# A change to a kernel

A Trainium2 kernel in Tile for eight cores. Each change is traced through the code before it is run; then its result is given, and at the end why.

## The inputs

From the reference program:

~~~python
kernel_name = 'mk_metaformer_d1_conv_nhwc768_r4_41262d'
~~~

The reference program's inputs, by name, type and shape, before any split over the cores:

~~~text
x: bfloat16 [4, 32, 32, 192]
L0_conv_Wq: bfloat16 [192, 192]
L0_conv_bq: bfloat16 [192]
L0_conv_Wk: bfloat16 [192, 192]
L0_conv_bk: bfloat16 [192]
L0_conv_Wv: bfloat16 [192, 192]
L0_conv_bv: bfloat16 [192]
L0_conv_Wp: bfloat16 [192, 192]
L0_conv_bp: bfloat16 [192]
L0_conv_rel_h: bfloat16 [63, 16]
L0_conv_rel_w: bfloat16 [63, 16]
L0_ffn_w1: bfloat16 [768, 192]
L0_ffn_b1: bfloat16 [768]
L0_ffn_alpha_w1: bfloat16 [768]
L0_ffn_alpha_a1: bfloat16 [192]
L0_ffn_w2: bfloat16 [192, 768]
L0_ffn_b2: bfloat16 [192]
L0_ffn_alpha_w2: bfloat16 [192]
L0_ffn_alpha_a2: bfloat16 [768]
~~~

## The kernel

This version passes the check below.

~~~python
import concourse.bass as bass
from concourse import mybir
F32 = mybir.dt.float32
BF = mybir.dt.bfloat16
I8 = mybir.dt.int8
I32 = mybir.dt.int32
ACT = mybir.ActivationFunctionType
OP = mybir.AluOpType
AX = mybir.AxisListType
ET = mybir.EngineType
def input_shard_spec():
    return {"x": (("core_a", "core_b"), None, None, None)}
def win(ap, dims):
    return bass.AP(ap.tensor, ap.offset, [list(ap.ap[0])] + [list(d) for d in dims])
def kernel(tc, ins, outs):
    nc = tc.nc
    pe, dve, act, pool = nc.tensor, nc.vector, nc.scalar, nc.gpsimd
    from contextlib import ExitStack
    with ExitStack() as es:
        sb = es.enter_context(tc.tile_pool(name="sb", bufs=1))
        wk = es.enter_context(tc.tile_pool(name="wk", bufs=2))
        pp = es.enter_context(tc.tile_pool(name="pp", bufs=8))
        psS = es.enter_context(tc.tile_pool(name="psS", bufs=2, space=bass.MemoryType.PSUM))
        psM = es.enter_context(tc.tile_pool(name="psM", bufs=1, space=bass.MemoryType.PSUM))
        Mb = psM.tile([128, 512], F32, name="Mb")
        Obf = psM.tile([128, 512], F32, name="Ob")
        Ob = Obf[:, :].rearrange("p (i n) -> p i n", i=2)
        def S_tile(shape=(128, 3, 512), dt=F32):
            return psS.tile(list(shape), dt, name="S", tag="S")
        def M_view(rows, dt, *dims):
            n = 1
            for d in dims:
                n *= d
            v = Mb[0:rows, :] if dt == F32 else Mb[0:rows, :].bitcast(dt)
            names = "abc"[:len(dims)]
            return v[:, 0:n].rearrange(f"p ({' '.join(names)}) -> p {' '.join(names)}", **dict(zip(names, dims)))
        es.enter_context(tc.manual_schedule(engines={ET.PE, ET.Activation, ET.DVE}))
        xin = ins["x"].rearrange("b h w c -> (b h w) c")
        x = sb.tile([128, 8, 192], BF, name="x")
        xv = xin.rearrange("(p j) c -> p j c", j=8)
        nc.sync.dma_start(out=x[:, 0:4, :], in_=xv[:, 0:4, :])
        nc.scalar.dma_start(out=x[:, 4:8, :], in_=xv[:, 4:8, :])
        act.preload_act_table_set("natural_log_exp_and_others")
        def cload(name, shape, src, eng=nc.sync):
            t = sb.tile(shape, BF, name=name)
            eng.dma_start(out=t[:], in_=src)
            return t
        wq_s = cload("wq_s", [96, 2, 192], ins["L0_conv_Wq"].rearrange("(k p) n -> p k n", p=96))
        rel_s = sb.tile([63, 2, 16], BF, name="rel_s")
        nc.sync.dma_start(out=rel_s[:, 0, :], in_=ins["L0_conv_rel_w"][:, :])
        nc.sync.dma_start(out=rel_s[:, 1, :], in_=ins["L0_conv_rel_h"][:, :])
        wk_s = cload("wk_s", [96, 2, 192], ins["L0_conv_Wk"].rearrange("(k p) n -> p k n", p=96))
        ppid = nc.tensor.partition_id()
        phalf = pe.snap((ppid % 2) * 512)
        poff = pe.snap(16 - (ppid % 2) * 16)
        warm = sb.tile([128, 512], BF, name="warm")
        dve.memset(warm[:].bitcast(I32), 0)
        wqp = sb.tile([128, 2, 12, 32], BF, name="wqp")
        wkp = sb.tile([128, 2, 12, 32], BF, name="wkp")
        wv = sb.tile([128, 2, 192], BF, name="wv")
        dve.memset(wqp[:].bitcast(I32), 0)
        nc.sync.dma_start(out=wqp[96:97, 1, :, 0:16], in_=ins["L0_conv_bq"].rearrange("(o h c) -> o h c", o=1, c=16))
        nc.sync.dma_start(out=wv[0:96], in_=ins["L0_conv_Wv"].rearrange("(k p) n -> p k n", p=96))
        nc.sync.dma_start(out=wv[96:97, 1, :], in_=ins["L0_conv_bv"][None, :])
        io = sb.tile([128, 128], I32, name="io")
        pool.iota(io[:], [[1, 128]], base=128, channel_multiplier=-1)
        ioj = sb.tile([63, 63], I32, name="ioj")
        pool.iota(ioj[:], [[1, 63]], base=0, channel_multiplier=1)
        pool.memset(wkp[:].bitcast(I32), 0)
        rhw = sb.tile([63, 2, 4, 128], BF, name="rhw")
        pool.memset(rhw[:].bitcast(I32), 0)
        xnT = sb.tile([128, 2, 1024], BF, name="xnT")
        ident = sb.tile([128, 128], BF, name="ident")
        dve.tensor_single_scalar(ident[:], io[:], 128.0, OP.is_equal)
        j62 = sb.tile([63, 63], BF, name="j62")
        dve.tensor_single_scalar(j62[:], ioj[:], 62.0, OP.is_equal)
        io2 = sb.tile([128, 128], I32, name="io2")
        dve.tensor_single_scalar(io2[:], io[:], 31, OP.bitwise_and)
        i32t = sb.tile([128, 128], BF, name="i32t")
        dve.tensor_single_scalar(i32t[:], io2[:], 0.0, OP.is_equal)
        ohT = sb.tile([128, 32, 32], BF, name="ohT")
        dve.tensor_copy(ohT[:], i32t[:, 0:32].unsqueeze(2).to_broadcast([128, 32, 32]))
        eps6 = sb.tile([128, 1], F32, name="eps6")
        dve.memset(eps6[:], 1e-6)
        eps5 = sb.tile([128, 1], F32, name="eps5")
        dve.memset(eps5[:], 1e-5)
        pool.memset(xnT[96:97, 1, :].bitcast(I32), 0x3F803F80)
        spid = nc.sync.partition_id()
        shalf = spid % 2
        xo = sb.tile([128, 2, 2, 192], BF, name="xo")
        nc.sync.dma_start(out=xo[:], in_=xin[bass.ds(shalf * 512, 512), :].rearrange("(c p j) n -> p c j n", c=2, j=2))
        w1 = cload("w1", [128, 6, 192], ins["L0_ffn_w1"].rearrange("(p k) c -> p k c", k=6))
        w2 = cload("w2", [96, 2, 768], ins["L0_ffn_w2"].rearrange("(p k) n -> p k n", k=2))
        aw1 = cload("aw1", [128, 6], ins["L0_ffn_alpha_w1"].rearrange("(p k) -> p k", k=6))
        b1 = cload("b1", [128, 6], ins["L0_ffn_b1"].rearrange("(p k) -> p k", k=6))
        aw2 = cload("aw2", [96, 2], ins["L0_ffn_alpha_w2"].rearrange("(p k) -> p k", k=2))
        def bload(name, n):
            return cload(name, [128, n], ins[name][None, :].to_broadcast([128, n]))
        wp = sb.tile([128, 3, 192], BF, name="wp")
        pool.memset(wp[:].bitcast(I32), 0)
        for h in range(4):
            nc.sync.dma_start(out=wp[32 * h:32 * h + 16, :, :],
                              in_=ins["L0_conv_Wp"].rearrange("(g h c) n -> h c g n", h=4, c=16)[h])
        bp = bload("L0_conv_bp", 192)
        b2 = bload("L0_ffn_b2", 192)
        aw2b = bload("L0_ffn_alpha_w2", 192)
        aa1 = bload("L0_ffn_alpha_a1", 192)
        aa2 = bload("L0_ffn_alpha_a2", 768)
        def warmup(n, w=512):
            for i in range(n):
                pe.matmul(Obf[:, 0:w], lhsT=warm[:, 0:128], rhs=warm[:, 0:w], start=True, stop=True)
        warmup(10)
        for h in range(4):
            pool.tensor_copy(rhw[:, :, h, 32 * h:32 * h + 16], rel_s[:])
        pool.tensor_copy(wqp[0:96, :, :, 0:16], wq_s[:].rearrange("p k (h c) -> p k h c", c=16))
        pool.tensor_copy(wkp[0:96, :, :, 0:16], wk_s[:].rearrange("p k (h c) -> p k h c", c=16))
        trw = sb.tile([128, 4, 64], BF, name="trw")
        trh = sb.tile([128, 4, 48], BF, name="trh")
        wbw = sb.tile([128, 32, 128], BF, name="wbw")
        wbh = sb.tile([128, 16, 128], BF, name="wbh")
        def rel_tables():
            tw = Mb[:, 0:256].rearrange("p (h a) -> p h a", a=64)
            th = Mb[:, 256:448].rearrange("p (h a) -> p h a", a=48)
            for h in range(4):
                pe.matmul(tw[:, h, 0:63], lhsT=rhw[:, 0, h, :], rhs=j62[:], start=True, stop=True)
            for h in range(4):
                pe.matmul(th[:, h, 0:47], lhsT=rhw[:, 1, h, :], rhs=j62[:, bass.ds(poff, 47)], start=True, stop=True)
            act.copy(trh[:, :, 0:47], th[:, :, 0:47])
            act.copy(trw[:, :, 0:63], tw[:, :, 0:63])
            for h in range(4):
                pool.tensor_copy(wbh[:, :, 32 * h:32 * h + 32], win(trh[:, h, 0:1], [[1, 16], [1, 32]]))
        def rel_windows(h):
            dve.tensor_copy(wbw[:, :, 32 * h:32 * h + 32], win(trw[:, h, 0:1], [[1, 32], [1, 32]]))
        def ln_tiles(n, name):
            return (sb.tile([128, n, 6], F32, name="st" + name), sb.tile([128, n, 2], F32, name="mv" + name),
                    sb.tile([128, 3, n], F32, name="rn" + name))
        def ln_stats(L, src, js):
            for j in js:
                dve.bn_stats(L[0][:, j, :], src(j))
            for j in js:
                dve.bn_aggr(L[1][:, j, :], L[0][:, j:j + 1, :])
        def ln_rstd(L, eps):
            act.activation(L[2][:, 0], L[1][:, :, 1], ACT.Ln, bias=eps[:])
            act.activation(L[2][:, 1], L[2][:, 0], ACT.Exp, scale=-0.5)
        def ln_shift(L, extra=None):
            rs, nb = L[2][:, 1], L[2][:, 2]
            if extra is not None:
                dve.tensor_scalar(rs, rs, extra, None, OP.mult)
            dve.scalar_tensor_tensor(nb, L[1][:, :, 0], -1.0, rs, OP.mult, OP.mult)
            return rs, nb
        xn = sb.tile([128, 8, 192], BF, name="xn")
        xnTv = xnT[0:96].rearrange("c k (p j) -> c k j p", j=8)
        LA = [ln_tiles(4, f"a{q}") for q in range(2)]
        def norm_x(q, jj, eng):
            rs, nb = LA[q][2][:, 1], LA[q][2][:, 2]
            j = 4 * q + jj
            if eng is act:
                act.activation(xn[:, j, :], x[:, j, :], ACT.Identity, bias=nb[:, jj:jj + 1], scale=rs[:, jj:jj + 1])
            else:
                dve.tensor_scalar(xn[:, j, :], x[:, j, :], rs[:, jj:jj + 1], nb[:, jj:jj + 1], OP.mult, OP.add)
        def transpose_x(tp, q, jj):
            for k in range(2):
                pe.transpose(tp[:, k, jj, :], xn[:, 4 * q + jj, 96 * k:96 * k + 96], ident[:])
        ln_stats(LA[0], lambda j: x[:, j, :], range(4))
        ln_rstd(LA[0], eps6)
        rel_tables()
        ln_stats(LA[1], lambda j: x[:, 4 + j, :], range(2))
        ln_shift(LA[0])
        tp0 = S_tile([96, 2, 4, 128], BF)
        for jj in range(2):
            norm_x(0, jj, dve)
        norm_x(0, 3, act)
        ln_stats(LA[1], lambda j: x[:, 4 + j, :], range(2, 4))
        ln_rstd(LA[1], eps6)
        norm_x(0, 2, dve)
        ln_shift(LA[1])
        for jj in range(4):
            transpose_x(tp0, 0, jj)
            warmup(1)
        for jj in range(3):
            norm_x(1, jj, dve)
        norm_x(1, 3, act)
        rel_windows(0)
        rel_windows(1)
        tp1 = S_tile([96, 2, 4, 128], BF)
        act.copy(xnTv[:, 0, 0:4, :], tp0[:, 0])
        for jj in range(4):
            transpose_x(tp1, 1, jj)
            warmup(1)
        dve.tensor_copy(xnTv[:, 1, 0:4, :], tp0[:, 1])
        rel_windows(2)
        rel_windows(3)
        act.copy(xnTv[:, 0, 4:8, :], tp1[:, 0])
        dve.tensor_copy(xnTv[:, 1, 4:8, :], tp1[:, 1])
        KA = (96, 97)
        qg = sb.tile([128, 3, 512], BF, name="qg")
        kg = sb.tile([128, 3, 1024], BF, name="kg")
        vp = sb.tile([128, 8, 12, 32], BF, name="vp")
        qh = sb.tile([128, 3, 512], BF, name="qh")
        qw = sb.tile([128, 3, 512], BF, name="qw")
        pool.memset(vp[:, :, :, 16:32], 1.0)
        qga = qg[:].rearrange("p g (a w) -> p g a w", w=32)
        qwa = qw[:].rearrange("p g (a w) -> p g w a", w=32)
        def mm_q(ps, g):
            for k in range(2):
                pe.matmul(ps, lhsT=wqp[0:KA[k], k, 4 * g:4 * g + 4, :],
                          rhs=xnT[0:KA[k], k, bass.ds(phalf, 512)], start=k == 0, stop=k == 1)
        def mm_k(ps, g, i):
            for k in range(2):
                pe.matmul(ps, lhsT=wkp[0:96, k, 4 * g:4 * g + 4, :], rhs=xnT[0:96, k, 512 * i:512 * i + 512],
                          start=k == 0, stop=k == 1)
        def mm_h(ps, g):
            v = ps.rearrange("p (a w) -> p a w", w=32)
            for a in range(16):
                pe.matmul(v[:, a, :], lhsT=wbh[:, 15 - a, :], rhs=qga[:, g, a, :], start=True, stop=True)
        def mm_w(ps, g):
            v = ps.rearrange("p (w a) -> p w a", a=16)
            for w in range(32):
                pe.matmul(v[:, w, :], lhsT=wbw[:, 31 - w, :], rhs=qga[:, g, :, w], start=True, stop=True)
        def mm_v(ps, b):
            for i in range(2):
                for k in range(2):
                    pe.matmul(ps[:, 192 * i:192 * i + 192], lhsT=xnT[0:KA[k], k, 128 * (b + i):128 * (b + i) + 128],
                              rhs=wv[0:KA[k], k, :], start=k == 0, stop=k == 1)
        def out_w(g, ps):
            dve.tensor_copy(qwa[:, g], ps.rearrange("p (w a) -> p w a", a=16))
        def out_v(b, ps):
            dve.tensor_copy(vp[:, b:b + 2, :, 0:16], ps[:, 0:384].rearrange("p (b h c) -> p b h c", b=2, c=16))
        s0 = S_tile()
        s1 = S_tile()
        mm_q(s0[:, 0, :], 0)
        mm_k(s1[:, 0, :], 0, 0)
        mm_k(s1[:, 1, :], 0, 1)
        dve.tensor_copy(qg[:, 0], s0[:, 0])
        act.mul(kg[:, 0, 0:512], s1[:, 0], 0.25)
        mm_h(s0[:, 1, :], 0)
        mm_w(s0[:, 2, :], 0)
        act.copy(qh[:, 0], s0[:, 1])
        out_w(0, s0[:, 2])
        mm_v(s1[:, 2, :], 0)
        mm_v(Mb, 2)
        mm_v(Obf, 4)
        act.mul(kg[:, 0, 512:1024], s1[:, 1], 0.25)
        out_v(0, s1[:, 2])
        out_v(2, Mb)
        out_v(4, Obf)
        def job_q(g):
            mm_q(Mb[:, :], g)
            dve.tensor_copy(qg[:, g], Mb[:, :])
        def job_k(g, i):
            mm_k(Mb[:, :], g, i)
            dve.tensor_scalar(kg[:, g, 512 * i:512 * i + 512], Mb[:, :], 0.25, None, OP.mult)
        def job_h(g):
            mm_h(Mb, g)
            dve.tensor_copy(qh[:, g], Mb[:, :])
        def job_w(g):
            mm_w(Mb, g)
            out_w(g, Mb)
        def job_v(b):
            mm_v(Mb, b)
            out_v(b, Mb)
        W = {}
        def prep_scalars():
            a1 = sb.tile([128, 4], F32, name="a1")
            dve.tensor_reduce(a1[:, 0:1], aa1[:], AX.X, OP.add)
            dve.tensor_reduce(a1[:, 1:2], aa2[:], AX.X, OP.add)
            dve.tensor_scalar(a1[:, 0:1], a1[:, 0:1], 1.0 / 192, None, OP.mult)
            dve.tensor_scalar(a1[:, 1:2], a1[:, 1:2], 1.0 / 768, None, OP.mult)
            dve.reciprocal(a1[:, 2:4], a1[:, 0:2])
            a1m, a2m, W["ia1"], W["ia2"] = (a1[:, i:i + 1] for i in range(4))
            W["s1"] = sb.tile([128, 6], F32, name="s1")
            dve.tensor_scalar(W["s1"][:], aw1[:], a1m, None, OP.mult)
            W["b1"] = sb.tile([128, 6], F32, name="b1f")
            dve.tensor_copy(W["b1"][:], b1[:])
            W["gam"] = sb.tile([128, 192], F32, name="gam")
            dve.tensor_scalar(W["gam"][:], aw2b[:], a2m, None, OP.mult)
            lim = sb.tile([128, 4], F32, name="lim")
            dve.tensor_scalar(lim[:, 0:1], W["ia2"], 10.0, None, OP.mult)
            dve.tensor_scalar(lim[:, 1:2], W["ia2"], -10.0, None, OP.mult)
            dve.tensor_tensor(lim[:, 2:3], lim[:, 0:1], lim[:, 1:2], OP.max)
            dve.tensor_tensor(lim[:, 3:4], lim[:, 0:1], lim[:, 1:2], OP.min)
            dve.tensor_scalar(lim[:, 0:1], lim[:, 2:3], 7.0, None, OP.min)
            W["hi"] = lim[:, 0:1]
            lo8 = sb.tile([128, 1], I8, name="lo8")
            dve.tensor_scalar(lo8[:], lim[:, 3:4], -8.0, None, OP.max)
            dve.tensor_copy(lim[:, 1:2], lo8[:])
            W["lo"] = lim[:, 1:2]
            W["iaw1"] = sb.tile([128, 6], F32, name="iaw1")
            dve.reciprocal(W["iaw1"][:], aw1[:])
            W["iaw2"] = sb.tile([96, 2], F32, name="iaw2")
            dve.reciprocal(W["iaw2"][:], aw2[:])
            W["xr"] = sb.tile([128, 2, 2, 192], F32, name="xr")
            pool.tensor_tensor(W["xr"][:], xo[:], bp[:].unsqueeze(1).unsqueeze(1).to_broadcast([128, 2, 2, 192]), OP.add)
        w18 = sb.tile([128, 6, 192], I8, name="w18")
        wq1 = sb.tile([128, 6, 192], BF, name="wq1")
        w28 = sb.tile([96, 2, 768], I8, name="w28")
        wq2 = sb.tile([96, 2, 768], BF, name="wq2")
        wq1T = sb.tile([96, 2, 6, 128], BF, name="wq1T")
        wq2T = sb.tile([128, 6, 192], BF, name="wq2T")
        wq2v = wq2[:].rearrange("p c (h k) -> p c k h", k=6)
        wq2Tv = wq2T[:].rearrange("p k (d c) -> p c k d", c=2)
        def prep_w1(i):
            for k in (3 * i, 3 * i + 1, 3 * i + 2):
                dve.tensor_scalar(w18[:, k], w1[:, k], W["iaw1"][:, k:k + 1], None, OP.mult)
            dve.tensor_scalar(wq1[:, 3 * i:3 * i + 3], w18[:, 3 * i:3 * i + 3], 7.0, -8.0, OP.min, OP.max)
        def prep_w2(c):
            dve.tensor_scalar(w28[:, c], w2[:, c], W["iaw2"][:, c:c + 1], None, OP.mult)
            dve.tensor_scalar(wq2[:, c], w28[:, c], 7.0, -8.0, OP.min, OP.max)
        def job_w1t(c):
            m = M_view(96, BF, 6, 128)
            for k in range(6):
                pe.transpose(m[:, k, :], wq1[:, k, 96 * c:96 * c + 96], ident[:])
            dve.tensor_copy(wq1T[:, c], m)
        def job_w2t(c):
            m = M_view(128, BF, 6, 96)
            for k in range(6):
                pe.transpose(m[:, k, :], wq2v[:, c, k, :], ident[0:96, 0:96])
            dve.tensor_copy(wq2Tv[:, c], m)
        on = sb.tile([128, 3, 512], BF, name="on")
        onv = on[:].rearrange("p g (c t j) -> p g c j t", c=2, j=2)
        t_ = sb.tile([128, 2, 2, 192], F32, name="t_")
        tb = sb.tile([128, 2, 2, 192], F32, name="tb")
        xq8 = sb.tile([128, 2, 2, 192], I8, name="xq8")
        xq = sb.tile([128, 2, 2, 192], BF, name="xq")
        xqT = sb.tile([96, 2, 2, 256], BF, name="xqT")
        hq = sb.tile([128, 2, 6, 256], BF, name="hq")
        yo = sb.tile([128, 2, 2, 192], BF, name="yo")
        yf = sb.tile([128, 2, 2, 192], F32, name="yf")
        LB = [ln_tiles(2, f"b{c}") for c in range(2)]
        def tail_proj(c):
            m = M_view(128, F32, 2, 192)
            for j in range(2):
                for g in range(3):
                    pe.matmul(m[:, j], lhsT=onv[:, g, c, j, :], rhs=wp[:, g, :], start=g == 0, stop=g == 2)
            for j in range(2):
                dve.tensor_tensor(t_[:, c, j], m[:, j], W["xr"][:, c, j], OP.add)
            pool.tensor_tensor(tb[:, c], t_[:, c], b2[:].unsqueeze(1).to_broadcast([128, 2, 192]), OP.add)
            ln_stats(LB[c], lambda j: t_[:, c, j, :], range(2))
        def tail_rstd(c):
            ln_rstd(LB[c], eps5)
        def tail_quant(c):
            rs, nb = ln_shift(LB[c], W["ia1"])
            for j in range(2):
                dve.tensor_scalar(xq8[:, c, j], t_[:, c, j], rs[:, j:j + 1], nb[:, j:j + 1], OP.mult, OP.add)
                dve.tensor_scalar(xq[:, c, j], xq8[:, c, j], 7.0, -8.0, OP.min, OP.max)
        def tail_xqT(c):
            m = M_view(96, BF, 2, 2, 128)
            for j in range(2):
                for k in range(2):
                    pe.transpose(m[:, k, j, :], xq[:, c, j, 96 * k:96 * k + 96], ident[:])
            dve.tensor_copy(xqT[:, c].rearrange("p k (j t) -> p k j t", j=2), m)
        def tail_ffn1(c):
            s = S_tile([128, 6, 256])
            for k in range(6):
                for i in range(2):
                    pe.matmul(s[:, k, :], lhsT=wq1T[:, i, k, :], rhs=xqT[:, c, i], start=i == 0, stop=i == 1)
            act.preload_act_table_set("gelu_and_others")
            for k in range(6):
                gl = wk.tile([128, 256], F32, name="gl")
                act.activation(gl[:], s[:, k, :], ACT.Gelu, bias=W["b1"][:, k:k + 1], scale=W["s1"][:, k:k + 1])
                g8 = wk.tile([128, 256], I8, name="g8")
                dve.tensor_scalar(g8[:], gl[:], W["ia2"], W["hi"], OP.mult, OP.min)
                dve.tensor_scalar(hq[:, c, k], g8[:], W["lo"], None, OP.max)
            if c == 0:
                act.preload_act_table_set("natural_log_exp_and_others")
        def tail_ffn2(c):
            m = M_view(128, F32, 2, 192)
            for k in range(6):
                for j in range(2):
                    pe.matmul(m[:, j], lhsT=hq[:, c, k, 128 * j:128 * j + 128], rhs=wq2T[:, k, :],
                              start=k == 0 and j == 0, stop=k == 5 and j == 1)
            for j in range(2):
                dve.tensor_tensor(yf[:, c, j], m[:, j], W["gam"][:], OP.mult)
                dve.tensor_tensor(yo[:, c, j], yf[:, c, j], tb[:, c, j], OP.add)
        every = [sb.tile([128, 8, 384], BF, name=f"every{c}") for c in range(2)]
        ov = outs[0].rearrange("b h w c -> (b h w c)").rearrange("(r c p f) -> c p r f", r=8, c=2, p=128)
        def tail_gather(c):
            with tc.collective(replica_groups=[list(range(8))], shared_outs=[every[c][:]], sems=1) as cc:
                (recv,) = cc.sems
                cc.remote_dma_broadcast_einops(every[c][:], yo[:, c].rearrange("p j c -> p (j c)"), remote_sem=recv,
                                               repeat="R p f -> S p R f")
                cc.wait_inc(recv, 16, acquire=[every[c][:]])
            if c == 0:
                nc.sync.dma_start(out=ov[c], in_=every[c][:])
            else:
                nc.sync.dma_start(out=ov[c, :, 0:4], in_=every[c][:, 0:4])
                nc.scalar.dma_start(out=ov[c, :, 4:8], in_=every[c][:, 4:8])
        seq = [(c, g, b2_, h) for c in range(2) for g in range(3) for b2_ in range(4) for h in range(4)]
        tiles = [seq[3 * i:3 * i + 3] for i in range(32)]
        quads = [(c, g, b2_) for c in range(2) for g in range(3) for b2_ in range(4)]
        O, P = {}, {}
        def scores(t):
            s = S_tile()
            def each():
                for sub in range(2):
                    for i, (c, g, bb, h) in enumerate(tiles[t]):
                        yield (s[:, i, 256 * sub:256 * sub + 256], slice(32 * h, 32 * h + 32), g, 2 * bb + sub,
                               slice(256 * c, 256 * c + 256), sub)
            for o, r, g, b, q, sub in each():
                pe.matmul(o, lhsT=kg[r, g, 128 * b:128 * b + 128], rhs=qg[r, g, q], start=sub == 0, stop=False)
            for o, r, g, b, q, sub in each():
                pe.matmul(o, lhsT=ohT[r, 4 * b:4 * b + 4, :], rhs=qh[r, g, q],
                          start=False, stop=False)
            for o, r, g, b, q, sub in each():
                pe.matmul(o, lhsT=i32t[r, :], rhs=qw[r, g, q], start=False, stop=sub == 1)
            p = pp.tile([128, 3, 512], BF, name="P", tag="P")
            act.activation(p[:], s[:], ACT.Exp)
            for i, job in enumerate(tiles[t]):
                P[job] = p[:, i, :]
        def av(quad):
            c, g, bb = quad
            if bb == 0:
                O[c, g] = Ob[:, (3 * c + g) % 2, :]
            for sub in range(2):
                for h in range(4):
                    pe.matmul(O[c, g][32 * h:32 * h + 32], lhsT=vp[:, 2 * bb + sub, 4 * g + h, :],
                              rhs=P[c, g, bb, h][:, 256 * sub:256 * sub + 256],
                              start=bb == 0 and sub == 0, stop=bb == 3 and sub == 1)
            if bb == 3:
                normalise(c, g)
        def normalise(c, g):
            l = wk.tile([128, 256], F32, name="l")
            dve.stream_shuffle(l[:], O[c, g], [16] * 32)
            r = wk.tile([128, 256], F32, name="r")
            if (c, g) != (1, 2):
                dve.reciprocal(r[:], l[:])
            else:
                act.activation(r[:], l[:], ACT.Ln)
                act.activation(r[:], r[:], ACT.Exp, scale=-1.0)
            dve.tensor_tensor(on[:, g, 256 * c:256 * c + 256], O[c, g], r[:], OP.mult)
        plan = {
            0: [(job_v, 6)], 1: [(job_q, 1)], 2: [(job_k, 1, 0)], 3: [(job_w, 1)], 4: [(job_h, 1)], 5: [(job_k, 1, 1)],
            6: [(job_q, 2)], 7: [(job_k, 2, 0)], 8: [(job_w, 2)], 9: [(job_h, 2)], 10: [(job_k, 2, 1), (prep_scalars,)],
            11: [(prep_w1, 0)], 12: [(prep_w1, 1)], 13: [(job_w1t, 0), (prep_w2, 0)], 14: [(job_w1t, 1), (prep_w2, 1)],
            15: [(job_w2t, 0)], 16: [(job_w2t, 1)],
            21: [(tail_proj, 0)], 23: [(tail_rstd, 0), (tail_quant, 0)], 25: [(tail_xqT, 0)], 26: [(tail_ffn1, 0)],
            30: [(tail_ffn2, 0), (tail_gather, 0)],
        }
        nq = 0
        for t in range(32):
            scores(t)
            if t % 2 == 1:
                while nq < 24 and 4 * nq + 3 < 3 * (t - 1):
                    av(quads[nq])
                    nq += 1
            for f, *a in plan.get(t, ()):
                f(*a)
        while nq < 24:
            av(quads[nq])
            nq += 1
        tail_proj(1)
        tail_rstd(1)
        tail_quant(1)
        tail_xqT(1)
        tail_ffn1(1)
        tail_ffn2(1)
        tail_gather(1)
~~~

## The check

Each version is built for the chip and then run in the instruction-level simulator with its race detector on. The run must end, and the outputs must be finite and agree with the reference within bounds. A version can fail by a data race, a semaphore race, a deadlock, NaN or inf, wrong values, a read of memory that it has not written, or a refusal by the build. The simulator fills memory that was never written with NaN and refuses most reads of bytes that still belong to an earlier tile. Tile gives a tile its slot at its first write; tiles of one tag take their slots in the order in which the code first writes them, while other ready work may be reordered; a deadlock over slots is found when the kernel is built. The race detector takes semaphore waits and drains, with what follows from them, as order. Queue order serves between TensorE's matmuls and transposes, except in the row-tile case below; on another engine it does not order a compute instruction's write after an earlier compute instruction's read, whatever the distance. It also counts as data races, when nothing orders them, two engines on one PSUM bank and 32-partition quadrant, reads included; two matmuls from different row tiles of one tiling mode into one bank and quadrant; and two Pool instructions in which different Q7 cores both read or both write the same 16 partitions, the cores being counted from each operand's start partition. A wait on an engine's compute instruction covers its earlier compute instructions. Most reads of SBUF or PSUM bytes last written under another tensor's name are refused, padding included.

## Change 1, to the kernel above

~~~diff
--- before.py
+++ after.py
@@ -20,13 +20,9 @@
         sb = es.enter_context(tc.tile_pool(name="sb", bufs=1))
         wk = es.enter_context(tc.tile_pool(name="wk", bufs=2))
         pp = es.enter_context(tc.tile_pool(name="pp", bufs=8))
-        psS = es.enter_context(tc.tile_pool(name="psS", bufs=2, space=bass.MemoryType.PSUM))
         psM = es.enter_context(tc.tile_pool(name="psM", bufs=1, space=bass.MemoryType.PSUM))
         Mb = psM.tile([128, 512], F32, name="Mb")
-        Obf = psM.tile([128, 512], F32, name="Ob")
-        Ob = Obf[:, :].rearrange("p (i n) -> p i n", i=2)
-        def S_tile(shape=(128, 3, 512), dt=F32):
-            return psS.tile(list(shape), dt, name="S", tag="S")
+        Ob = psM.tile([128, 512], F32, name="Ob")
         def M_view(rows, dt, *dims):
             n = 1
             for d in dims:
@@ -59,9 +55,10 @@
         wkp = sb.tile([128, 2, 12, 32], BF, name="wkp")
         wv = sb.tile([128, 2, 192], BF, name="wv")
         dve.memset(wqp[:].bitcast(I32), 0)
-        nc.sync.dma_start(out=wqp[96:97, 1, :, 0:16], in_=ins["L0_conv_bq"].rearrange("(o h c) -> o h c", o=1, c=16))
+        nc.sync.dma_start(out=wqp[112:113, 1, :, 0:16], in_=ins["L0_conv_bq"].rearrange("(o h c) -> o h c", o=1, c=16))
+        dve.memset(wv[96:128, 1, :].bitcast(I32), 0)
         nc.sync.dma_start(out=wv[0:96], in_=ins["L0_conv_Wv"].rearrange("(k p) n -> p k n", p=96))
-        nc.sync.dma_start(out=wv[96:97, 1, :], in_=ins["L0_conv_bv"][None, :])
+        nc.sync.dma_start(out=wv[112:113, 1, :], in_=ins["L0_conv_bv"][None, :])
         io = sb.tile([128, 128], I32, name="io")
         pool.iota(io[:], [[1, 128]], base=128, channel_multiplier=-1)
         ioj = sb.tile([63, 63], I32, name="ioj")
@@ -78,13 +75,17 @@
         dve.tensor_single_scalar(io2[:], io[:], 31, OP.bitwise_and)
         i32t = sb.tile([128, 128], BF, name="i32t")
         dve.tensor_single_scalar(i32t[:], io2[:], 0.0, OP.is_equal)
-        ohT = sb.tile([128, 32, 32], BF, name="ohT")
-        dve.tensor_copy(ohT[:], i32t[:, 0:32].unsqueeze(2).to_broadcast([128, 32, 32]))
+        wbh = sb.tile([128, 32, 4, 32], BF, name="wbh")
+        idv = ident[:].rearrange("p (h c) -> p h c", c=32)[:, :, 0:16].unsqueeze(1).to_broadcast([128, 16, 4, 16])
+        dve.tensor_copy(wbh[:, 0:16, :, 0:16], idv)
+        e112 = sb.tile([128, 1], F32, name="e112")
+        dve.tensor_copy(e112[:], ident[:, 112:113])
+        xc = xnT[96:128, 1, :].rearrange("p (r a w) -> p r a w", r=2, a=16)
+        idk = ident[96:128, 96:112]
         eps6 = sb.tile([128, 1], F32, name="eps6")
         dve.memset(eps6[:], 1e-6)
         eps5 = sb.tile([128, 1], F32, name="eps5")
         dve.memset(eps5[:], 1e-5)
-        pool.memset(xnT[96:97, 1, :].bitcast(I32), 0x3F803F80)
         spid = nc.sync.partition_id()
         shalf = spid % 2
         xo = sb.tile([128, 2, 2, 192], BF, name="xo")
@@ -106,21 +107,27 @@
         aw2b = bload("L0_ffn_alpha_w2", 192)
         aa1 = bload("L0_ffn_alpha_a1", 192)
         aa2 = bload("L0_ffn_alpha_a2", 768)
+        psP = tc.tile_pool(name="psP", bufs=1, space=bass.MemoryType.PSUM)
+        pP = psP.__enter__()
+        def P_tile(i, shape=(128, 512), dt=F32):
+            return pP.tile(list(shape), dt, name=f"P{i}", tag=f"P{i}")
         def warmup(n, w=512):
             for i in range(n):
-                pe.matmul(Obf[:, 0:w], lhsT=warm[:, 0:128], rhs=warm[:, 0:w], start=True, stop=True)
+                pe.matmul(Ob[:, 0:w], lhsT=warm[:, 0:128], rhs=warm[:, 0:w], start=True, stop=True)
         warmup(10)
         for h in range(4):
             pool.tensor_copy(rhw[:, :, h, 32 * h:32 * h + 16], rel_s[:])
         pool.tensor_copy(wqp[0:96, :, :, 0:16], wq_s[:].rearrange("p k (h c) -> p k h c", c=16))
         pool.tensor_copy(wkp[0:96, :, :, 0:16], wk_s[:].rearrange("p k (h c) -> p k h c", c=16))
+        pool.tensor_scalar(wkp[96:128, 1, :, 16:32], idk.unsqueeze(1).to_broadcast([32, 12, 16]), 4.0, None, OP.mult)
+        pool.tensor_copy(wbh[:, 16:32, :, 0:16], idv)
         trw = sb.tile([128, 4, 64], BF, name="trw")
         trh = sb.tile([128, 4, 48], BF, name="trh")
         wbw = sb.tile([128, 32, 128], BF, name="wbw")
-        wbh = sb.tile([128, 16, 128], BF, name="wbh")
         def rel_tables():
-            tw = Mb[:, 0:256].rearrange("p (h a) -> p h a", a=64)
-            th = Mb[:, 256:448].rearrange("p (h a) -> p h a", a=48)
+            tt = P_tile(4)
+            tw = tt[:, 0:256].rearrange("p (h a) -> p h a", a=64)
+            th = tt[:, 256:448].rearrange("p (h a) -> p h a", a=48)
             for h in range(4):
                 pe.matmul(tw[:, h, 0:63], lhsT=rhw[:, 0, h, :], rhs=j62[:], start=True, stop=True)
             for h in range(4):
@@ -128,7 +135,7 @@
             act.copy(trh[:, :, 0:47], th[:, :, 0:47])
             act.copy(trw[:, :, 0:63], tw[:, :, 0:63])
             for h in range(4):
-                pool.tensor_copy(wbh[:, :, 32 * h:32 * h + 32], win(trh[:, h, 0:1], [[1, 16], [1, 32]]))
+                pool.tensor_copy(wbh[:, :, h, 16:32], win(trh[:, h, 0:1], [[1, 32], [1, 16]]))
         def rel_windows(h):
             dve.tensor_copy(wbw[:, :, 32 * h:32 * h + 32], win(trw[:, h, 0:1], [[1, 32], [1, 32]]))
         def ln_tiles(n, name):
@@ -160,43 +167,43 @@
                 dve.tensor_scalar(xn[:, j, :], x[:, j, :], rs[:, jj:jj + 1], nb[:, jj:jj + 1], OP.mult, OP.add)
         def transpose_x(tp, q, jj):
             for k in range(2):
-                pe.transpose(tp[:, k, jj, :], xn[:, 4 * q + jj, 96 * k:96 * k + 96], ident[:])
+                pe.transpose(tp[k][:, jj, :], xn[:, 4 * q + jj, 96 * k:96 * k + 96], ident[:])
         ln_stats(LA[0], lambda j: x[:, j, :], range(4))
+        dve.tensor_scalar(xc, idk.unsqueeze(1).unsqueeze(3).to_broadcast([32, 2, 16, 32]), e112[96:128, :], None, OP.add)
         ln_rstd(LA[0], eps6)
         rel_tables()
         ln_stats(LA[1], lambda j: x[:, 4 + j, :], range(2))
         ln_shift(LA[0])
-        tp0 = S_tile([96, 2, 4, 128], BF)
+        tp0 = [P_tile(i, (96, 4, 128), BF) for i in (0, 1)]
+        tp1 = [P_tile(i, (96, 4, 128), BF) for i in (2, 3)]
+        norm_x(0, 3, act)
         for jj in range(2):
             norm_x(0, jj, dve)
-        norm_x(0, 3, act)
         ln_stats(LA[1], lambda j: x[:, 4 + j, :], range(2, 4))
         ln_rstd(LA[1], eps6)
         norm_x(0, 2, dve)
         ln_shift(LA[1])
+        norm_x(1, 3, act)
         for jj in range(4):
             transpose_x(tp0, 0, jj)
             warmup(1)
         for jj in range(3):
             norm_x(1, jj, dve)
-        norm_x(1, 3, act)
+        act.copy(xnTv[:, 0, 0:4, :], tp0[0][:])
         rel_windows(0)
-        rel_windows(1)
-        tp1 = S_tile([96, 2, 4, 128], BF)
-        act.copy(xnTv[:, 0, 0:4, :], tp0[:, 0])
         for jj in range(4):
             transpose_x(tp1, 1, jj)
             warmup(1)
-        dve.tensor_copy(xnTv[:, 1, 0:4, :], tp0[:, 1])
+        dve.tensor_copy(xnTv[:, 1, 0:4, :], tp0[1][:])
+        act.copy(xnTv[:, 0, 4:8, :], tp1[0][:])
+        dve.tensor_copy(xnTv[:, 1, 4:8, :], tp1[1][:])
+        rel_windows(1)
         rel_windows(2)
-        rel_windows(3)
-        act.copy(xnTv[:, 0, 4:8, :], tp1[:, 0])
-        dve.tensor_copy(xnTv[:, 1, 4:8, :], tp1[:, 1])
-        KA = (96, 97)
+        KA = (96, 113)
         qg = sb.tile([128, 3, 512], BF, name="qg")
         kg = sb.tile([128, 3, 1024], BF, name="kg")
         vp = sb.tile([128, 8, 12, 32], BF, name="vp")
-        qh = sb.tile([128, 3, 512], BF, name="qh")
+        qh = [sb.tile([128, 3, 512], BF, name=f"qh{i}") for i in range(2)]
         qw = sb.tile([128, 3, 512], BF, name="qw")
         pool.memset(vp[:, :, :, 16:32], 1.0)
         qga = qg[:].rearrange("p g (a w) -> p g a w", w=32)
@@ -207,14 +214,14 @@
                           rhs=xnT[0:KA[k], k, bass.ds(phalf, 512)], start=k == 0, stop=k == 1)
         def mm_k(ps, g, i):
             for k in range(2):
-                pe.matmul(ps, lhsT=wkp[0:96, k, 4 * g:4 * g + 4, :], rhs=xnT[0:96, k, 512 * i:512 * i + 512],
+                pe.matmul(ps, lhsT=wkp[0:KA[k], k, 4 * g:4 * g + 4, :], rhs=xnT[0:KA[k], k, 512 * i:512 * i + 512],
                           start=k == 0, stop=k == 1)
-        def mm_h(ps, g):
-            v = ps.rearrange("p (a w) -> p a w", w=32)
+        def mm_h(ps, g, i):
+            v = ps[:, :].rearrange("p (a w) -> p a w", w=32)
             for a in range(16):
-                pe.matmul(v[:, a, :], lhsT=wbh[:, 15 - a, :], rhs=qga[:, g, a, :], start=True, stop=True)
+                pe.matmul(v[:, a, :], lhsT=wbh[:, 16 * i + 15 - a, :, :], rhs=qga[:, g, a, :], start=True, stop=True)
         def mm_w(ps, g):
-            v = ps.rearrange("p (w a) -> p w a", a=16)
+            v = ps[:, :].rearrange("p (w a) -> p w a", a=16)
             for w in range(32):
                 pe.matmul(v[:, w, :], lhsT=wbw[:, 31 - w, :], rhs=qga[:, g, :, w], start=True, stop=True)
         def mm_v(ps, b):
@@ -223,36 +230,40 @@
                     pe.matmul(ps[:, 192 * i:192 * i + 192], lhsT=xnT[0:KA[k], k, 128 * (b + i):128 * (b + i) + 128],
                               rhs=wv[0:KA[k], k, :], start=k == 0, stop=k == 1)
         def out_w(g, ps):
-            dve.tensor_copy(qwa[:, g], ps.rearrange("p (w a) -> p w a", a=16))
+            dve.tensor_copy(qwa[:, g], ps[:, :].rearrange("p (w a) -> p w a", a=16))
         def out_v(b, ps):
             dve.tensor_copy(vp[:, b:b + 2, :, 0:16], ps[:, 0:384].rearrange("p (b h c) -> p b h c", b=2, c=16))
-        s0 = S_tile()
-        s1 = S_tile()
-        mm_q(s0[:, 0, :], 0)
-        mm_k(s1[:, 0, :], 0, 0)
-        mm_k(s1[:, 1, :], 0, 1)
-        dve.tensor_copy(qg[:, 0], s0[:, 0])
-        act.mul(kg[:, 0, 0:512], s1[:, 0], 0.25)
-        mm_h(s0[:, 1, :], 0)
-        mm_w(s0[:, 2, :], 0)
-        act.copy(qh[:, 0], s0[:, 1])
-        out_w(0, s0[:, 2])
-        mm_v(s1[:, 2, :], 0)
-        mm_v(Mb, 2)
-        mm_v(Obf, 4)
-        act.mul(kg[:, 0, 512:1024], s1[:, 1], 0.25)
-        out_v(0, s1[:, 2])
-        out_v(2, Mb)
-        out_v(4, Obf)
+        q0, k0, k1, h0, h1, w0 = (P_tile(i) for i in range(6))
+        mm_q(q0[:], 0)
+        mm_k(k0[:], 0, 0)
+        dve.tensor_copy(qg[:, 0], q0[:])
+        act.mul(kg[:, 0, 0:512], k0[:], 0.25)
+        mm_v(Mb, 0)
+        mm_v(Ob, 2)
+        mm_h(h0[:], 0, 0)
+        rel_windows(3)
+        mm_w(w0[:], 0)
+        act.copy(qh[0][:, 0], h0[:])
+        out_w(0, w0[:])
+        mm_k(k1[:], 0, 1)
+        mm_h(h1[:], 0, 1)
+        act.mul(kg[:, 0, 512:1024], k1[:], 0.25)
+        out_v(0, Mb)
+        out_v(2, Ob)
+        dve.tensor_copy(qh[1][:, 0], h1[:])
+        psP.__exit__(None, None, None)
+        psS = es.enter_context(tc.tile_pool(name="psS", bufs=2, space=bass.MemoryType.PSUM, reuse_waits="tile"))
+        def S_tile(shape=(128, 3, 512), dt=F32):
+            return psS.tile(list(shape), dt, name="S", tag="S")
         def job_q(g):
             mm_q(Mb[:, :], g)
             dve.tensor_copy(qg[:, g], Mb[:, :])
         def job_k(g, i):
             mm_k(Mb[:, :], g, i)
             dve.tensor_scalar(kg[:, g, 512 * i:512 * i + 512], Mb[:, :], 0.25, None, OP.mult)
-        def job_h(g):
-            mm_h(Mb, g)
-            dve.tensor_copy(qh[:, g], Mb[:, :])
+        def job_h(g, i):
+            mm_h(Mb, g, i)
+            dve.tensor_copy(qh[i][:, g], Mb[:, :])
         def job_w(g):
             mm_w(Mb, g)
             out_w(g, Mb)
@@ -388,7 +399,7 @@
         seq = [(c, g, b2_, h) for c in range(2) for g in range(3) for b2_ in range(4) for h in range(4)]
         tiles = [seq[3 * i:3 * i + 3] for i in range(32)]
         quads = [(c, g, b2_) for c in range(2) for g in range(3) for b2_ in range(4)]
-        O, P = {}, {}
+        P = {}
         def scores(t):
             s = S_tile()
             def each():
@@ -397,10 +408,7 @@
                         yield (s[:, i, 256 * sub:256 * sub + 256], slice(32 * h, 32 * h + 32), g, 2 * bb + sub,
                                slice(256 * c, 256 * c + 256), sub)
             for o, r, g, b, q, sub in each():
-                pe.matmul(o, lhsT=kg[r, g, 128 * b:128 * b + 128], rhs=qg[r, g, q], start=sub == 0, stop=False)
-            for o, r, g, b, q, sub in each():
-                pe.matmul(o, lhsT=ohT[r, 4 * b:4 * b + 4, :], rhs=qh[r, g, q],
-                          start=False, stop=False)
+                pe.matmul(o, lhsT=kg[r, g, 128 * b:128 * b + 128], rhs=qh[b // 4][r, g, q], start=sub == 0, stop=False)
             for o, r, g, b, q, sub in each():
                 pe.matmul(o, lhsT=i32t[r, :], rhs=qw[r, g, q], start=False, stop=sub == 1)
             p = pp.tile([128, 3, 512], BF, name="P", tag="P")
@@ -409,30 +417,35 @@
                 P[job] = p[:, i, :]
         def av(quad):
             c, g, bb = quad
-            if bb == 0:
-                O[c, g] = Ob[:, (3 * c + g) % 2, :]
             for sub in range(2):
                 for h in range(4):
-                    pe.matmul(O[c, g][32 * h:32 * h + 32], lhsT=vp[:, 2 * bb + sub, 4 * g + h, :],
+                    pe.matmul(Ob[32 * h:32 * h + 32, 0:256], lhsT=vp[:, 2 * bb + sub, 4 * g + h, :],
                               rhs=P[c, g, bb, h][:, 256 * sub:256 * sub + 256],
                               start=bb == 0 and sub == 0, stop=bb == 3 and sub == 1)
             if bb == 3:
                 normalise(c, g)
         def normalise(c, g):
             l = wk.tile([128, 256], F32, name="l")
-            dve.stream_shuffle(l[:], O[c, g], [16] * 32)
             r = wk.tile([128, 256], F32, name="r")
+            o = on[:, g, 256 * c:256 * c + 256]
             if (c, g) != (1, 2):
+                ob = wk.tile([128, 256], F32, name="ob")
+                dve.tensor_copy(ob[:], Ob[:, 0:256])
+                dve.stream_shuffle(l[:], ob[:], [16] * 32)
                 dve.reciprocal(r[:], l[:])
+                dve.tensor_tensor(o, ob[:], r[:], OP.mult)
             else:
+                dve.stream_shuffle(l[:], Ob[:, 0:256], [16] * 32)
                 act.activation(r[:], l[:], ACT.Ln)
                 act.activation(r[:], r[:], ACT.Exp, scale=-1.0)
-            dve.tensor_tensor(on[:, g, 256 * c:256 * c + 256], O[c, g], r[:], OP.mult)
+                dve.tensor_tensor(o, Ob[:, 0:256], r[:], OP.mult)
         plan = {
-            0: [(job_v, 6)], 1: [(job_q, 1)], 2: [(job_k, 1, 0)], 3: [(job_w, 1)], 4: [(job_h, 1)], 5: [(job_k, 1, 1)],
-            6: [(job_q, 2)], 7: [(job_k, 2, 0)], 8: [(job_w, 2)], 9: [(job_h, 2)], 10: [(job_k, 2, 1), (prep_scalars,)],
-            11: [(prep_w1, 0)], 12: [(prep_w1, 1)], 13: [(job_w1t, 0), (prep_w2, 0)], 14: [(job_w1t, 1), (prep_w2, 1)],
-            15: [(job_w2t, 0)], 16: [(job_w2t, 1)],
+            0: [(job_q, 1)], 1: [(job_v, 4)], 2: [(job_k, 1, 0)], 3: [(job_w, 1)], 4: [(job_h, 1, 0)],
+            5: [(job_k, 1, 1)], 6: [(job_v, 6), (job_q, 2)], 7: [(job_h, 1, 1)], 8: [(job_k, 2, 0), (job_w, 2)],
+            9: [(job_h, 2, 0)], 10: [(prep_scalars,)],
+            11: [(job_k, 2, 1), (prep_w1, 0)], 12: [(job_h, 2, 1), (prep_w1, 1)],
+            14: [(job_w1t, 0), (prep_w2, 0)], 16: [(job_w1t, 1), (prep_w2, 1)],
+            18: [(job_w2t, 0)], 20: [(job_w2t, 1)],
             21: [(tail_proj, 0)], 23: [(tail_rstd, 0), (tail_quant, 0)], 25: [(tail_xqT, 0)], 26: [(tail_ffn1, 0)],
             30: [(tail_ffn2, 0), (tail_gather, 0)],
         }
@@ -443,6 +456,8 @@
                 while nq < 24 and 4 * nq + 3 < 3 * (t - 1):
                     av(quads[nq])
                     nq += 1
+                    if nq % 4 == 0:
+                        break
             for f, *a in plan.get(t, ()):
                 f(*a)
         while nq < 24:
~~~

### Trace

1. The diff, in its order.
- PSUM: `psS` is removed at the top; `Obf` and its two-half view become one tile `Ob`; `Mb` stays.
- The bias row moves from partition 96 to 112 in `wqp`, `wv` and `xnT`; `wv[96:128, 1]` gets a memset.
- `ohT` goes. `wbh` becomes [128, 32, 4, 32]; `e112`, `xc` and `idk` are new; the Pool memset of `xnT[96:97]` goes.
- Pool `psP` has tags P0 to P5 with bufs=1. Two Pool instructions are new, one on `wkp[96:128]` and one on `wbh[:, 16:32]`.
- `rel_tables` uses P4; transposes use P0 to P3; norms and copies are reordered.
- `KA` is (96, 113); `mm_k` uses it; `qh` is a list of two; `mm_h` takes a half index.
- The first projections use P0 to P5; `psP` closes; `psS` opens with `reuse_waits="tile"`.
- `scores` drops the `ohT` pass; `av` always uses `Ob[:, 0:256]`; `normalise` copies to `ob`; the plan is reshuffled, and a `break` is added at each fourth quad.

2. PSUM space. `Mb` and `Ob` take two banks. P0 to P5 take one bank each, since the [96, 4, 128] BF tiles are 1 KiB and pad to a bank. That is 8 of 8. After `psP.__exit__`, `psS` needs 2 × 3 = 6 banks. It fits. The effect of `reuse_waits="tile"` is not printed, so nothing is rested on it.

3. Tags of `psP`. P0: `tp0[0]`, then `q0`. P1: `tp0[1]`, `k0`. P2: `tp1[0]`, `k1`. P3: `tp1[1]`, `h0`. P4: `tt`, `h1`. P5: `w0`. Each first tile's last reader (`act.copy(xnTv...)`, `dve.tensor_copy(xnTv...)`, the two copies of `th` and `tw`) stands earlier in the text than the second tile's first matmul. In-order engines therefore have no cycle. `q0` to `w0` are written over all 512 columns and 128 rows before being read; `tw` and `th` are read only at columns 0:63 and 0:47, which were written.

4. Who writes the new rows of `xnT`? `xc` is `xnT[96:128, 1]` as (2, 16, 32). The value is `ident[p, 96 + a] + e112[p]`. Rows 96 to 111 are one-hot in a, the image row modulo 16. Row 112 has zero from `idk` and 1 from `e112`. Rows 113 to 127 are zero. The transposed copies write only `xnT[0:96]`. All 113 rows are written before `mm_q`. The tensor input and pointer scalar both start at partition 96, hence one quadrant.

5. Do those one-hot rows leak into q or v? `wqp` is wholly zeroed, row 112 alone gets `bq`, so rows 96 to 111 contribute zero. `wv[96:128, 1, :]` is zeroed before the DMA to row 112. No leak. `wkp` rows 96 to 111 get 4.0 on the diagonal in columns 16:32, and row 112 gets 0, so k keeps no bias. After the 0.25 factor, `kg` row 32h+16+i is exactly 1 where the image row modulo 16 is i.

6. `wbh`. Columns 0:16 are the identity for all 32 first indices (DVE 0:16, Pool 16:32). Columns 16:32 come from `win(trh[:, h, 0:1], [[1, 32], [1, 16]])`, value `trh[h, y + i]`, highest index 31 + 15 = 46, inside the 47 written. `mm_h` uses y = 16·half + 15 − a, so output row 32h+16+i has index 15 − a + (16·half + i). The old form had 15 − a + c with c the key row, so they agree. Rows 0:16 reproduce bf16 q exactly. Every element of `wbh` is written.

7. Scores. `qh[b // 4]`: block b of 128 tokens is four image rows, so blocks 0 to 3 are half 0 and 4 to 7 half 1. One matmul gives the scaled product plus the row bias, and `i32t` with `qw` adds the width bias. Flags: sub 0 starts and clears the bank, sub 1 overwrites cleared bits, and the second pass accumulates. Each bank i holds one job, so one row tile. The values agree with the former version.

8. Is each operand ready in the new plan? Group 1 begins at job 16, tile 5; q at 0, k half 0 at 2, w at 3, h half 0 at 4. Its bb=2 begins at job 24, tile 8; k at 5, h at 7. Group 2 begins at job 32, tile 10; q at 6, k and w at 8, h at 9. Its bb=2 is job 40, tile 13; k at 11, h at 12. For v, blocks 0 to 3 precede the loop, 4 and 5 come at t=1 and are used by quad 2 at t=5; 6 and 7 come at t=6 and are used by quad 3 at t=7. All are in time.

9. Could the `break` starve the eight P slots? After the odd t, nq is: t=3:1, 5:3, 7:4, 9:6, 11:7, 13:8, 15:10, 17:12, 19:13, 21:15, 23:16, 25:18, 27:19, 29:20, 31:22. Tile t needs 3(t − 7) jobs consumed. t=15: 24 needed, 32 consumed. t=17: 30 against 40. t=31: 72 against 80. No deadlock. `tail_proj(0)` at 21 needs 12 quads, reached at 17. The last loop does quads 22 and 23.

10. One `Ob` half for all groups. Quad bb=0 has `start` per column quadrant and follows `normalise` in the text, so Tile orders it after the DVE reads of `Ob`. `ob` is fully written before `stream_shuffle` reads it. The (1, 2) branch has one PSUM operand in `tensor_tensor`, the other being `r`. `Ob` as `mm_v` target is evacuated by `out_v(2, Ob)` before any `av`.

11. Tail preparations: `prep_scalars` at 10 precedes `prep_w1` at 11 and 12; transposes at 14, 16, 18, 20 follow their sources and precede `tail_ffn1` at 26 and `tail_ffn2` at 30.

12. The new Pool instructions. `pool.tensor_scalar(wkp[96:128, ...], idk...)` starts at partition 96, so cores counted from the start are 0 and 1. `pool.memset(wkp[:])` wrote those partitions with cores 6 and 7. That is an overlapping write, which Tile's access tracking sees and must order. Then `pool.tensor_copy(wbh[:, 16:32, :, 0:16], idv)` reads `ident[96:128]` with cores 6 and 7, while the `tensor_scalar` reads it with 0 and 1. The check counts both-read. Does anything order the two? No data dependency joins them. The Trainium skill says consecutive Pool instructions are no barrier between the cores.

13. Against step 12, the former kernel had `pool.memset(xnT[96:97...])` directly before `pool.memset(wp[:])`: core 0 and core 6 writing partitions 96 to 111, in different tensors and with no data dependency. It passed, so either such pairs are ordered by Tile or only common bytes count. In the second case the shared reads of `ident` columns 96:112 remain exposed. The printed lines do not decide which; it remains the one open risk.

14. SBUF growth: `wbh` +4 KiB, `qh` +3 KiB, `ob` 2 KiB, less `ohT` 2 KiB; the large tiles (24 KiB of P, 12 KiB of `every`) are far below 208 KiB. PSUM sharing between engines: ACT reads P0, P2 while DVE reads P1, P3, in separate banks.

15. Weighing. Arithmetic, readiness, slots and banks all close. The riskiest new access is the pair of Pool reads of `ident[96:128]`; the nearest closing line is the earlier `xnT[96:97]` memset beside the `wp` memset, a similar pair in a passing kernel, though only partial evidence. The forecast is a pass, with a data race as the main alternative.

Verdict before the run: it passes the check (chance of passing: 71 in 100).

### Result

The version passed the check.

## Why change 1 passed

A near version read memory that it had not written, or went out of bounds:

~~~text
concourse.bass_interp.WorkerFailure: Worker process crashed during simulation: 1 (exit code 1), 2 (exit code 1), 3 (exit code 1), 4 (exit code 1), 5 (exit code 1), 6 (exit code 1), 7 (exit code 1), 8 (exit code 1)
Worker 1 raised RuntimeError: Attempt to read data for sbuf tensor wbw_210 (id: 40) accessed memory that's partially uninitialized
(The other workers' errors are in this exception's `raised`, and on stderr.)
~~~

From that version to this one:

~~~diff
--- before.py
+++ after.py
@@ -242,6 +242,6 @@
         mm_v(Ob, 2)
         mm_h(h0[:], 0, 0)
+        rel_windows(3)
         mm_w(w0[:], 0)
-        rel_windows(3)
         act.copy(qh[0][:, 0], h0[:])
         out_w(0, w0[:])
@@ -441,7 +441,7 @@
                 dve.tensor_tensor(o, Ob[:, 0:256], r[:], OP.mult)
         plan = {
-            0: [(job_q, 1)], 1: [(job_v, 4)], 2: [(job_k, 1, 0)], 3: [(job_w, 1)], 4: [(job_h, 1, 0), (job_v, 6)],
-            5: [(job_k, 1, 1)], 6: [(job_h, 1, 1)],
-            7: [(job_q, 2)], 8: [(job_k, 2, 0)], 9: [(job_w, 2)], 10: [(job_h, 2, 0), (prep_scalars,)],
+            0: [(job_q, 1)], 1: [(job_v, 4)], 2: [(job_k, 1, 0)], 3: [(job_w, 1)], 4: [(job_h, 1, 0)],
+            5: [(job_k, 1, 1)], 6: [(job_v, 6), (job_q, 2)], 7: [(job_h, 1, 1)], 8: [(job_k, 2, 0), (job_w, 2)],
+            9: [(job_h, 2, 0)], 10: [(prep_scalars,)],
             11: [(job_k, 2, 1), (prep_w1, 0)], 12: [(job_h, 2, 1), (prep_w1, 1)],
             14: [(job_w1t, 0), (prep_w2, 0)], 16: [(job_w1t, 1), (prep_w2, 1)],
~~~

The new order most easily breaks at the first width-bias product. `mm_w(w0[:], 0)` uses `lhsT=wbw[:, 31 - w, :]`, all 128 columns of `wbw`. `rel_windows(h)` writes 32 of them each, and columns 96 to 127 come only from `rel_windows(3)`. The change moved that call from before the projections to between `mm_h(h0[:], 0, 0)` and `mm_w(w0[:], 0)`. Because it stands before `mm_w`, Tile sees a DVE write followed by a PE read and makes the matmuls wait.

The near version had the two lines the other way round, so `mm_w` read `wbw` with its last quarter never written: "sbuf tensor wbw_210 ... partially uninitialized". The write, coming later in the text, could only be ordered after the read. The deciding rule, from the check and the message, is that a read such as this matmul's must follow a write of all its bytes in the code.

The near plan had a second such fault, which the message does not name and no run shows: `10: [(job_h, 2, 0), ...]` runs after `scores(10)`, whose job 32 reads `qh[0]` of group 2. The passing plan has it at 9. The other producers also precede their readers: `job_v` 6 at 6 before quad 3 at 7, `job_h` 1, 1 at 7 before tile 8.

The trace in hindsight. The forecast was right. The trace never tested the place that could most easily fail: no step asks whether `rel_windows(3)` precedes `mm_w(w0[:], 0)`, and step 6 follows only `wbh`. Step 8 is the useful one; its tiles, jobs and plan entries recount correctly, and it covers the near plan's second fault. Step 9's quad counts and slot needs also recount.

Step 13 is false in "core 0 and core 6 writing partitions 96 to 111": core 0 of `pool.memset(xnT[96:97...])` wrote partition 96 only. Step 13 also rested on a guess about the detector. The result settles that the detector did not report the paired Pool reads of `ident`; it does not show why, nor what a chip does.

To carry over. When a table that is built in slices has its last slice moved later to overlap other work, find the first matmul that reads the whole width and check that every slice's write stands before it in the code. Do the same for each job moved in a plan against the tile whose scores read it.
